# Two PSUM bank sets for the relation-table build, and a reordered one-hot and message loop on the vector engine

A Trainium2 kernel in raw Bass, reviewed for correctness before it was run.

## The reference

~~~python
import numpy as np
import jax
import jax.numpy as jnp
def _softmax(x, axis=-1):
    return jax.nn.softmax(x, axis=axis)
def _gelu(x):
    return jax.nn.gelu(x, approximate=True)
def _silu(x):
    return jax.nn.silu(x)
def _sigmoid(x):
    return jax.nn.sigmoid(x)
def _layernorm(x, axis=-1, eps=1e-05):
    m = jnp.mean(x, axis=axis, keepdims=True)
    v = jnp.var(x, axis=axis, keepdims=True)
    return (x - m) / jnp.sqrt(v + eps)
def _scatter_add(tgt, idx, src, axis=0):
    return tgt.at[idx].add(src)
def _segment_sum(src, seg, n):
    return jax.ops.segment_sum(src, seg, n)
kernel_name = 'mk_gnn_preln_d4_gnn_r8_634df8'
def setup_inputs(seed: int=0):
    np.random.seed(seed)
    _w = jnp.asarray
    def _rec_inputs():
        import jax
        import jax.numpy as jnp
        _gk = jax.random.key(seed)
        x = -0.0005121 + 1.001 * jax.random.normal(jax.random.fold_in(_gk, 1), (6250, 64), jnp.float32)
        src = jax.random.randint(jax.random.fold_in(_gk, 2), (200000,), 0, 6250, jnp.int32)
        dst = jax.random.randint(jax.random.fold_in(_gk, 3), (200000,), 0, 6250, jnp.int32)
        _o = jnp.argsort(dst, stable=True)
        src = src[_o]
        dst = dst[_o]
        edge_attr_48 = 5.93493e-05 + 1.00006 * jax.random.normal(jax.random.fold_in(_gk, 13), (200000, 48), jnp.float32)
        edge_attr_64 = -8.62073e-06 + 0.999901 * jax.random.normal(jax.random.fold_in(_gk, 14), (200000, 64), jnp.float32)
        edge_type_16 = jax.random.randint(jax.random.fold_in(_gk, 16), (200000,), 0, 16, jnp.int32)
        return (x, src, dst, edge_attr_48, edge_attr_64, edge_type_16)
    x, src, dst, edge_attr_48, edge_attr_64, edge_type_16 = _rec_inputs()
    def _L0_gnn_setup():
        import jax, jax.numpy as jnp
        import numpy as np
        N_NODES = 6250
        N_EDGES = 62500
        IN_DIM = 64
        OUT_DIM = 64
        NUM_RELS = 16
        key = jax.random.key(seed)
        ks = jax.random.split(key, 8)
        h = jax.random.normal(ks[0], (N_NODES, IN_DIM), dtype=jnp.float32)
        he = jax.random.normal(ks[1], (N_EDGES, IN_DIM), dtype=jnp.float32)
        src = jax.random.randint(ks[2], (N_EDGES,), 0, N_NODES)
        dst = jax.random.randint(ks[3], (N_EDGES,), 0, N_NODES)
        rel = jax.random.randint(ks[4], (N_EDGES,), 0, NUM_RELS)
        W_shared = jax.random.normal(ks[5], (OUT_DIM, IN_DIM), dtype=jnp.float32) * (2.0 / (IN_DIM + OUT_DIM)) ** 0.5
        W_attn = jax.random.normal(ks[6], (1, 3 * OUT_DIM), dtype=jnp.float32) * (2.0 / (3 * OUT_DIM + 1)) ** 0.5
        W_rel = jax.random.normal(ks[7], (NUM_RELS, IN_DIM, OUT_DIM), dtype=jnp.float32) * (2.0 / (IN_DIM + OUT_DIM)) ** 0.5
        return {'h': h, 'he': he, 'src': src, 'dst': dst, 'rel': rel, 'W_shared': W_shared, 'W_attn': W_attn, 'W_rel': W_rel}
    _L0_gnn_all = _L0_gnn_setup()
    _L0_gnn_in = {k: v for k, v in _L0_gnn_all.items() if k in ('W_shared', 'W_attn', 'W_rel')}
    del _L0_gnn_all
    def _L1_gnn_setup():
        import jax, jax.numpy as jnp
        import numpy as np
        N_NODES = 12500
        N_EDGES = 156250
        D_FEAT = 64
        def _aggregate(x, src, dst, num_nodes):
            return jax.ops.segment_sum(x[src], dst, num_segments=num_nodes)
        key = jax.random.key(seed)
        kx, ke = jax.random.split(key)
        x = jax.random.normal(kx, (N_NODES, D_FEAT), dtype=jnp.float32)
        edge_index = jax.random.randint(ke, (2, N_EDGES), 0, N_NODES, dtype=jnp.int64)
        return {'x': x, 'edge_index': edge_index}
    _L1_gnn_all = _L1_gnn_setup()
    _L1_gnn_in = {k: v for k, v in _L1_gnn_all.items() if k in ()}
    del _L1_gnn_all
    def _L2_gnn_setup():
        import jax, jax.numpy as jnp
        import numpy as np
        N_NODES = 6250
        def _gcn_conv(x, W, b, src, dst, dinv, n):
            h = x @ W
            norm = dinv[src] * dinv[dst]
            msg = h[src] * norm[:, None]
            out = jax.ops.segment_sum(msg, dst, num_segments=n)
            return out + b
        key = jax.random.key(seed)
        ks = jax.random.split(key, 10)
        n, e, cin, chid = (N_NODES, 75000, 64, 128)
        x = jax.random.normal(ks[0], (n, cin), dtype=jnp.float32)
        edge_index = jax.random.randint(ks[1], (2, e), 0, n, dtype=jnp.int64)
        def glorot(k, fi, fo):
            s = jnp.sqrt(6.0 / (fi + fo)).astype(jnp.float32)
            return jax.random.uniform(k, (fi, fo), jnp.float32, -s, s)
        return {'x': x, 'edge_index': edge_index, 'W1': glorot(ks[2], cin, chid), 'b1': jnp.zeros((chid,), jnp.float32), 'W2': glorot(ks[3], chid, cin), 'b2': jnp.zeros((cin,), jnp.float32), 'W3': glorot(ks[4], cin, chid), 'b3': jnp.zeros((chid,), jnp.float32), 'W4': glorot(ks[5], chid, cin), 'b4': jnp.zeros((cin,), jnp.float32)}
    _L2_gnn_all = _L2_gnn_setup()
    _L2_gnn_in = {k: v for k, v in _L2_gnn_all.items() if k in ('W1', 'b1', 'W2', 'b2', 'W3', 'b3', 'W4', 'b4')}
    del _L2_gnn_all
    def _L3_gnn_setup():
        import jax, jax.numpy as jnp
        import numpy as np
        N_NODES = 12500
        N_EDGES = 200000
        NODE_D = 64
        EDGE_D = 48
        U_D = 32
        N_GRAPHS = 64
        HIDDEN = 128
        OUT_D = 64
        IN_D = NODE_D + EDGE_D + U_D
        key = jax.random.key(seed)
        ks = jax.random.split(key, 10)
        x = jax.random.normal(ks[0], (N_NODES, NODE_D), dtype=jnp.float32)
        edge_index = jax.random.randint(ks[1], (2, N_EDGES), 0, N_NODES, dtype=jnp.int64)
        edge_attr = jax.random.normal(ks[2], (N_EDGES, EDGE_D), dtype=jnp.float32)
        u = jax.random.normal(ks[3], (N_GRAPHS, U_D), dtype=jnp.float32)
        batch = jnp.sort(jax.random.randint(ks[4], (N_NODES,), 0, N_GRAPHS, dtype=jnp.int64))
        W1 = jax.random.normal(ks[5], (IN_D, HIDDEN), dtype=jnp.float32) / np.sqrt(IN_D)
        b1 = jnp.zeros((HIDDEN,), dtype=jnp.float32)
        W2 = jax.random.normal(ks[6], (HIDDEN, HIDDEN), dtype=jnp.float32) / np.sqrt(HIDDEN)
        b2 = jnp.zeros((HIDDEN,), dtype=jnp.float32)
        W3 = jax.random.normal(ks[7], (HIDDEN, OUT_D), dtype=jnp.float32) / np.sqrt(HIDDEN)
        b3 = jnp.zeros((OUT_D,), dtype=jnp.float32)
        return {'x': x, 'edge_index': edge_index, 'edge_attr': edge_attr, 'u': u, 'batch': batch, 'W1': W1, 'b1': b1, 'W2': W2, 'b2': b2, 'W3': W3, 'b3': b3}
    _L3_gnn_all = _L3_gnn_setup()
    _L3_gnn_in = {k: v for k, v in _L3_gnn_all.items() if k in ('u', 'W1', 'b1', 'W2', 'b2', 'W3', 'b3')}
    del _L3_gnn_all
    return {'x': x, 'src': src, 'dst': dst, 'edge_attr_48': edge_attr_48, 'edge_attr_64': edge_attr_64, 'edge_type_16': edge_type_16, 'L0_gnn_W_shared': _L0_gnn_in['W_shared'], 'L0_gnn_W_attn': _L0_gnn_in['W_attn'], 'L0_gnn_W_rel': _L0_gnn_in['W_rel'], 'L2_gnn_W1': _L2_gnn_in['W1'], 'L2_gnn_b1': _L2_gnn_in['b1'], 'L2_gnn_W2': _L2_gnn_in['W2'], 'L2_gnn_b2': _L2_gnn_in['b2'], 'L2_gnn_W3': _L2_gnn_in['W3'], 'L2_gnn_b3': _L2_gnn_in['b3'], 'L2_gnn_W4': _L2_gnn_in['W4'], 'L2_gnn_b4': _L2_gnn_in['b4'], 'L3_gnn_u': _L3_gnn_in['u'], 'L3_gnn_W1': _L3_gnn_in['W1'], 'L3_gnn_b1': _L3_gnn_in['b1'], 'L3_gnn_W2': _L3_gnn_in['W2'], 'L3_gnn_b2': _L3_gnn_in['b2'], 'L3_gnn_W3': _L3_gnn_in['W3'], 'L3_gnn_b3': _L3_gnn_in['b3']}
def reference(x, src, dst, edge_attr_48, edge_attr_64, edge_type_16, L0_gnn_W_shared, L0_gnn_W_attn, L0_gnn_W_rel, L2_gnn_W1, L2_gnn_b1, L2_gnn_W2, L2_gnn_b2, L2_gnn_W3, L2_gnn_b3, L2_gnn_W4, L2_gnn_b4, L3_gnn_u, L3_gnn_W1, L3_gnn_b1, L3_gnn_W2, L3_gnn_b2, L3_gnn_W3, L3_gnn_b3):
    import jax
    import jax.numpy as jnp
    def _L0_gnn_ref(h, he, src, dst, rel, W_shared, W_attn, W_rel):
        import jax, jax.numpy as jnp
        import numpy as np
        N_NODES = 6250
        N_EDGES = 62500
        IN_DIM = 64
        OUT_DIM = 64
        NUM_RELS = 16
        Z = h @ W_shared.T
        ze = he @ W_shared.T
        Wa_s, Wa_e, Wa_d = jnp.split(W_attn, 3, axis=1)
        a = Z[src] @ Wa_s.T + ze @ Wa_e.T + Z[dst] @ Wa_d.T
        H_all = jnp.einsum('ni,rio->nro', h, W_rel)
        msg = H_all[src, rel] * a
        out = jax.ops.segment_sum(msg, dst, num_segments=N_NODES)
        return jax.nn.relu(out)
    def _L1_gnn_ref(x, edge_index):
        import jax, jax.numpy as jnp
        import numpy as np
        N_NODES = 12500
        N_EDGES = 156250
        D_FEAT = 64
        def _aggregate(x, src, dst, num_nodes):
            return jax.ops.segment_sum(x[src], dst, num_segments=num_nodes)
        num_nodes = x.shape[0]
        src, dst = (edge_index[0], edge_index[1])
        h = _aggregate(x, src, dst, num_nodes)
        h = jax.nn.relu(h)
        h = _aggregate(h, src, dst, num_nodes)
        return h
    def _L2_gnn_ref(x, edge_index, W1, b1, W2, b2, W3, b3, W4, b4):
        import jax, jax.numpy as jnp
        import numpy as np
        N_NODES = 6250
        def _gcn_conv(x, W, b, src, dst, dinv, n):
            h = x @ W
            norm = dinv[src] * dinv[dst]
            msg = h[src] * norm[:, None]
            out = jax.ops.segment_sum(msg, dst, num_segments=n)
            return out + b
        n = x.shape[0]
        loop = jnp.arange(n, dtype=edge_index.dtype)
        src = jnp.concatenate([edge_index[0], loop])
        dst = jnp.concatenate([edge_index[1], loop])
        deg = jax.ops.segment_sum(jnp.ones_like(dst, dtype=x.dtype), dst, num_segments=n)
        dinv = jnp.where(deg > 0, jax.lax.rsqrt(deg), 0.0)
        x_l1 = jax.nn.relu(_gcn_conv(x, W1, b1, src, dst, dinv, n))
        x_l2 = jax.nn.relu(_gcn_conv(x_l1, W2, b2, src, dst, dinv, n))
        x_l1_td = jax.nn.relu(_gcn_conv(x_l2, W3, b3, src, dst, dinv, n)) + x_l1
        x_out = jax.nn.relu(_gcn_conv(x_l1_td, W4, b4, src, dst, dinv, n)) + x
        return x_out
    def _L3_gnn_ref(x, edge_index, edge_attr, u, batch, W1, b1, W2, b2, W3, b3):
        import jax, jax.numpy as jnp
        import numpy as np
        N_NODES = 12500
        N_EDGES = 200000
        NODE_D = 64
        EDGE_D = 48
        U_D = 32
        N_GRAPHS = 64
        HIDDEN = 128
        OUT_D = 64
        IN_D = NODE_D + EDGE_D + U_D
        n = x.shape[0]
        seg = edge_index[0]
        sums = jax.ops.segment_sum(edge_attr, seg, num_segments=n)
        cnt = jax.ops.segment_sum(jnp.ones((edge_attr.shape[0],), edge_attr.dtype), seg, num_segments=n)
        v_e = sums / jnp.maximum(cnt, 1.0)[:, None]
        comb = jnp.concatenate([x, v_e, u[batch]], axis=1)
        h = jax.nn.relu(comb @ W1 + b1)
        h = jax.nn.relu(h @ W2 + b2)
        return h @ W3 + b3
    edge_index = jnp.stack([src, dst])
    batch0 = jnp.zeros((6250,), jnp.int32)
    h = jnp.maximum(_layernorm(x, axis=-1), 0.0)
    x = x + _L0_gnn_ref(h, edge_attr_64, src, dst, edge_type_16, L0_gnn_W_shared, L0_gnn_W_attn, L0_gnn_W_rel)
    h = jnp.maximum(_layernorm(x, axis=-1), 0.0)
    x = x + _L1_gnn_ref(h, edge_index)
    h = jnp.maximum(_layernorm(x, axis=-1), 0.0)
    x = x + _L2_gnn_ref(h, edge_index, L2_gnn_W1, L2_gnn_b1, L2_gnn_W2, L2_gnn_b2, L2_gnn_W3, L2_gnn_b3, L2_gnn_W4, L2_gnn_b4)
    h = jnp.maximum(_layernorm(x, axis=-1), 0.0)
    x = x + _L3_gnn_ref(h, edge_index, edge_attr_48, L3_gnn_u, batch0, L3_gnn_W1, L3_gnn_b1, L3_gnn_W2, L3_gnn_b2, L3_gnn_W3, L3_gnn_b3)
    return x
_drawn_inputs = setup_inputs
def setup_inputs(seed=0):
    import zlib
    import numpy as np
    out = dict(_drawn_inputs(seed))
    spreads = {'L2_gnn_b1': (0.0, 0.8),
     'L2_gnn_b2': (0.0, 2.0),
     'L2_gnn_b3': (0.0, 2.0),
     'L2_gnn_b4': (0.0, 2.0),
     'L3_gnn_b1': (0.0, 2.0),
     'L3_gnn_b2': (0.0, 2.0),
     'L3_gnn_b3': (0.0, 2.0)}
    factors = {'edge_attr_48': 8.0,
     'L2_gnn_W1': 8.0,
     'L2_gnn_W2': 8.0,
     'L2_gnn_W3': 8.0,
     'L2_gnn_W4': 8.0,
     'L3_gnn_u': 8.0,
     'L3_gnn_W1': 8.0,
     'L3_gnn_W2': 8.0,
     'L3_gnn_W3': 8.0}
    for name, (base, spread) in spreads.items():
        noise = np.random.default_rng([zlib.crc32(name.encode()), seed]).standard_normal(out[name].shape)
        drawn = base * np.exp(spread * noise) if base else spread * noise
        out[name] = jnp.asarray(drawn.astype(out[name].dtype))
    for name, factor in factors.items():
        out[name] = (out[name] * factor).astype(out[name].dtype)
    return out
~~~

## The kernel before

This version passed the check below.

Parts that the change does not touch are left out, as marked.

~~~python
import concourse.bass as bass
from concourse import mybir
from contextlib import ExitStack, contextmanager
N = 6250
E = 200000
D = 64
D48 = 48
R = 16
HID = 128
P = 128
BT = 4
NB = -(-N // (BT * P))
NT = NB * BT
NP = NT * P
NROW = NP + P
PAD_NODE = N + 50
K = 4
K3 = 2 * K
NC = -(-E // (P * K)) * K
ROUNDS = NC // K
NC3 = -(-E // (P * K3)) * K3
ROUNDS3 = NC3 // K3
ET = -(-NC // P)
NCT = ET * P
FULL = E // P
TAIL = E - FULL * P
EPS = 1e-5
SRC_T = -(-N // P)
GN = 16
NG = -(-N // GN)
CG = 6
A_SPLIT = 25
GW = SRC_T * GN
HG = 16
NH = -(-NG // HG)
COUNT_MAX = 16.0
RING = 32
LAG = 3
AHEAD = 5
TG = P // GN
assert NG == ROUNDS and NH % 2 == 1 and RING == TG * K
class Chain:
    def __init__(self, eng, sem):
        self.eng, self.sem = eng, sem
        self.base, self.i, self.per, self.k = 0, None, 0, 0
    def link(self, ins):
        ins.then_inc(self.sem, 1)
        self.k += 1
        at = self.base + self.k
        self.eng.wait_ge(self.sem, at if self.i is None else self.i * self.per + at)
    @contextmanager
    def over(self, trips, per):
        self.base, self.k = self.base + self.k, 0
        with self.eng.Fori(0, trips) as i:
            self.i, self.per = i, per
            yield i
        assert self.k == per, (self.k, per)
        self.base, self.i, self.k = self.base + per * trips, None, 0
def build(nc, A, out):
    f32, f16, i32, i16, f8 = mybir.dt.float32, mybir.dt.float16, mybir.dt.int32, mybir.dt.int16, mybir.dt.float8e4
    ALU, ACT, AX = mybir.AluOpType, mybir.ActivationFunctionType, mybir.AxisListType
    ctx = ExitStack()
    with ctx:
        def sb(name, shape, dt=f32):
            return ctx.enter_context(nc.sbuf_tensor(name, shape, dt))
        def sem(name):
            return ctx.enter_context(nc.semaphore(name))
        def dram(name, shape, dt=f32):
            return nc.dram_tensor(name, shape, dt, kind="Internal").ap()
        bank = [ctx.enter_context(nc.psum_tensor(f"bank{i}", [P, 512], f32)) for i in range(8)]
# ... lines 71 to 99 left out
        U = sb("U", [P, NT, D])
        G = sb("G", [P, NT, D])
# ... lines 102 to 159 left out
        RW = 2 * D + 1
# ... lines 161 to 188 left out
        S = {}
# ... lines 190 to 206 left out
        HE_ROUNDS = FULL // 16
        HE_REST = FULL - HE_ROUNDS * 16
        NODE_TAIL = N - (N // P) * P
        WHOLE = N // P
# ... lines 211 to 220 left out
        PASSES = [("l0", 2 * D + 1, "dst")] + [(f"agg{j}", D, "dst") for j in range(6)] + [("l3", D48 + 1, "src")]
        FAMILY = ["l0"] + ["agg"] * 6 + ["l3"]
        BEFORE = [0] + list(range(6)) + [0]
        DEPTH = [K] * 7 + [K3]
        COUNT = [NC] * 7 + [NC3]
# ... lines 226 to 232 left out
        def _(sp):
            for dst_ap, src_ap in small:
                sp.dma_start(dst_ap, src_ap, allow_slow_non_contiguous=True).then_inc(s("small_loaded"), 16)
            sp.wait_ge(s("memset_done"), 1)
            sp.dma_start(x[:, 0:WHOLE, :], A["x"][0:WHOLE * P, :].rearrange("(t p) d -> p t d", p=P)).then_inc(s("x_loaded"), 16)
# ... lines 238 to 247 left out
            sp.wait_ge(s("chunks_ready"), 1)
            sp.dma_start(starts_dram.rearrange("(t p) -> p t", p=P), first_chunk_i[:], allow_slow_non_contiguous=True).then_inc(s("starts_out"), 16)
            sp.wait_ge(s("starts_out"), 16)
            sp.dma_start(starts[:], starts_dram.rearrange("(a n) -> a n", a=1)).then_inc(s("starts_in"), 16)
# ... lines 252 to 270 left out
            rest2 = HE_REST - 8
            sp.dma_start(he[1][:, 0:rest2, :], he_piece(HE_ROUNDS * 16 + 8, rest2)).then_inc(s("he_loaded1"), 16)
            sp.dma_start(he[1][0:TAIL, rest2, :], A["edge_attr_64"][FULL * P:E, :]).then_inc(s("he_loaded1"), 16)
            for r in range(HE_ROUNDS * 2, ROUNDS3 - 1):
                for k in range(0, K3, K):
                    l3_edges(r, k)
            c = (ROUNDS3 - 1) * K3
            sp.wait_ge(s("l3_comb_done"), c + K)
            sp.dma_start(raw3_all[0:TAIL, FULL - c, 0:D48], A["edge_attr_48"][FULL * P:E, :]).then_inc(s("edges_tail"), 16)
            sp.wait_ge(s("edges_tail"), 16)
            sp.dma_start(raw3_all[:, 0:FULL - c, 0:D48], A["edge_attr_48"][c * P:FULL * P, :].rearrange("(c p) d -> p c d", p=P)) \
                .then_inc(s("edges_loaded0"), 16)
            sp.sem_inc(s("edges_loaded1"), 16)
            with sp.Fori(0, NB) as b:
                for q in range(BT):
                    sp.wait_ge(s("rel_staged"), b * BT + q + 1)
                    sp.dma_start(rel_table[bass.ds((b * BT + q) * P * R, P * R), :].rearrange("(p r) d -> p r d", r=R),
                                 rel_stage[q % 2]).then_inc(s(f"rel_stored{q % 2}"), 16)
            sp.wait_ge(s("rel_stored0"), 16 * NT // 2)
            sp.wait_ge(s("rel_stored1"), 16 * NT // 2)
            sp.sem_inc(s("rel_ready"), 1)
            def load_sums(j):
                name, fam, b = PASSES[j][0], FAMILY[j], BEFORE[j]
                for k in range(DEPTH[j]):
                    sp.wait_ge(s(f"{fam}_scattered{k}"), 16 * (COUNT[j] // DEPTH[j]) * (b + 1))
                for k in range(DEPTH[j]):
                    rows = node_rows(sums(j)[k])
                    if name == "l0":
                        pieces = [(ld[0], rows[:, :, 0:D]), (ld[1], rows[:, :, D:2 * D]), (ldc[:], rows[:, :, 2 * D])]
                    elif name == "l3":
                        pieces = [(ld[k % 2][:, :, 0:D48], rows[:, :, 0:D48]), (ldc[:], rows[:, :, D48])]
# ... lines 302 to 307 left out
                    for buf, view in pieces:
                        sp.dma_start(buf, view, allow_slow_non_contiguous=True).then_inc(s(f"{fam}_loaded{k % 2}"), 16)
                sp.wait_ge(s(f"{fam}_read"), b * K + DEPTH[j])
            sp.wait_ge(s("flag1_ready"), 1)
# ... lines 312 to 323 left out
            for a in range(6):
                sp.wait_ge(s("u_ready"), a + 1)
                with sp.If(flag2):
                    def half(at_row, slot, used, n=HG):
                        sp.wait_ge(s("half_mm"), used)
                        sp.dma_start(half_words[slot][:, 0:n * GW // 4].rearrange("p (g f) -> p g f", g=n), adjacency[bass.ds(at_row, n * P), :].rearrange("(g p) f -> p g f", p=P)) \
# ... lines 330 to 350 left out
        def _(pool):
# ... lines 352 to 398 left out
            pool.wait_ge(s("rel_ready"), 1)
            def gather_round(r, q, half):
                pool.wait_ge(s("summed"), r + (TG - AHEAD))
                pool.wait_ge(s(f"ring_in{q % 2}"), half * (16 * K))
                pool.tensor_copy(ring_idx[q % 2], rel_f[:, bass.ds(r * K, K)]).then_inc(s("ring_idx"), 1)
                pool.wait_ge(s("ring_idx"), r + 1)
# ... lines 405 to 426 left out
        def _(act):
# ... lines 428 to 456 left out
            def store_counts(g, q):
                act.wait_ge(s("summed"), g + (1 + TG))
                act.wait_ge(s("counts_stored"), g * 16)
                act.sem_inc(s("act_turn"), 1)
                w0 = A_SPLIT * GN
                b0, b1 = (bank[n] for n in count_bank[q % 2])
                act.copy(count_stage[:, 0:w0], b0[:, 0:w0], saturate=False)
                act.copy(count_stage[:, w0:GW], b1[:, 0:GW - w0], saturate=False)
                act.wait_ge(s("counts_read"), g + 1)
                act.activation(over_junk[:, 0:w0], b0[:, 0:w0], ACT.Relu, bias=minus_max[:], accum_out=over[:, bass.ds(g * 2, 1)])
                act.activation(over_junk[:, w0:GW], b1[:, 0:GW - w0], ACT.Relu, bias=minus_max[:],
                               accum_out=over[:, bass.ds(g * 2 + 1, 1)]).then_inc(s("counts_read"), 1)
                act.wait_ge(s("counts_read"), g + 2)
                act.dma_start(adjacency[bass.ds(g * P, P), :], count_words).then_inc(s("counts_stored"), 16)
            edge_pass(7)
            for k in range(K3):
                act.wait_ge(s(f"l3_scattered{k}"), 16 * ROUNDS3)
            rstd(1)
            with act.Fori(0, NB) as b:
                act.wait_ge(s("h_T"), b + 1)
                act.copy(hT[:], bank[0][0:D, :]).then_inc(s("hT_ready"), 1)
                for q in range(BT):
                    act.wait_ge(s("rel_mm"), b * BT + q + 1)
                    act.wait_ge(s(f"rel_stored{q % 2}"), (b * 2 + q // 2) * 16)
                    for half in range(2):
                        ins = act.copy(rel_stage[q % 2][:, half * 8:half * 8 + 8, D:2 * D],
                                       bank[1 + half][:, :].rearrange("p (r o) -> p r o", o=D))
                    ins.then_inc(s("rel_h"), 1)
            act.wait_ge(s("flag1_ready"), 1)
            flag1 = act.value_load(flags[0:1, 0:1], min_val=0, max_val=1)
            with act.If(flag1):
                def tile_out(t):
                    tile = bass.ds(t, 1)
                    act.copy(G[:, tile, :], bank[6][:, 0:D].unsqueeze(1))
                    act.copy(U[:, tile, :], bank[6][:, D:2 * D].unsqueeze(1))
                    act.copy(cnt[:, tile], bank[6][:, 2 * D:2 * D + 1]).then_inc(s("tile_out"), 1)
                with act.Fori(0, NG // TG) as b:
                    for q in range(TG):
                        store_counts(b * TG + q, q)
                    tile_out(b)
                for g in range(NG // TG * TG, NG):
                    store_counts(g, g)
                tile_out(NG // TG)
                act.wait_ge(s("tile_out"), NG // TG + 1)
                act.wait_ge(s("counts_stored"), NG * 16)
                act.sem_inc(s("adjacency_ready"), 1)
# ... lines 503 to 549 left out
                act.activation(xs[:], bank[2][:], ACT.Relu, bias=m_c1[:]).then_inc(s("mlp_h1"), 1)
                act.wait_ge(s("mlp_mm2"), b + 1)
                act.activation(xs2, bank[3][:], ACT.Relu, bias=m_b2[:]).then_inc(s("mlp_h2"), 1)
        @block.vector
        def _(v):
            ch = Chain(v, s("dve_chain"))
            link = lambda ins: chains[-1].link(ins)
            chains = [ch]
            fast = Chain(v, s("dve_fast_chain"))
            slow = Chain(v, s("dve_slow_chain"))
            v.sem_inc(s("he_free"), 2)
            v.sem_inc(s("dup_done"), K)
            for fam in ("l0", "agg", "l3"):
                v.sem_inc(s(f"{fam}_same_ready"), 2)
            v.sem_inc(s("acc_read"), 2)
            v.memset(verdict[:], 0)
            for t in (zeros[:], x[:], z, dup["src"], dup["dst"], he[0], he[1], idx_stage):
                v.memset(t, 0)
            for k in range(K):
                v.memset(raw[k][:], 1.0)
            link(v.memset(eps[:], EPS))
            v.memset(idx_stage[:, ET - 1, :], PAD_NODE).then_inc(s("memset_done"), 1)
            groups = [(g, min(4, ET - g * 4)) for g in range(-(-ET // 4))]
            done = 0
            for n, (tab, pad) in enumerate(((src_f, None), (dst_f, None), (rel_f, None))):
                v.wait_ge(s("idx_loaded"), 48 * (n + 1))
                if n:
                    v.wait_ge(s("idx_T"), len(groups) * n)
                v.tensor_copy(idx_f, idx_stage).then_inc(s("idx_cast"), 1)
                if n == 1:
                    v.wait_ge(s("idx_cast"), 2)
                    smaller = ld_all[:, 0:ET * (P - 1)].rearrange("p (t c) -> p t c", t=ET)
                    link(v.tensor_tensor(smaller, idx_f[:, :, 1:P], idx_f[:, :, 0:P - 1], ALU.is_lt))
                    link(v.tensor_reduce(verdict[:, 0:1], smaller, axis=AX.XY, op=ALU.add))
                for g, w in groups:
                    v.wait_ge(s("idx_T"), len(groups) * n + g + 1)
                    link(v.tensor_copy(tab[:, g * 512:g * 512 + w * P], bank[g][:, 0:w * P]))
            link(v.tensor_scalar(rel_f, rel_f, float(R - 1), None, ALU.min))
            link(v.scalar_tensor_tensor(rel_f, src_f[:], float(R), rel_f, ALU.mult, ALU.add))
            for name, tab in (("src", src_f), ("dst", dst_f)):
                hi, lo = key16[name]
                tmp = idx_stage.rearrange("p t c -> p (t c)")
                tmpf = idx_f.rearrange("p t c -> p (t c)")
# ... lines 593 to 595 left out
                link(v.tensor_copy(lo[:], tmpf))
                link(v.tensor_tensor(hi[:], tab[:], tmpf, ALU.subtract))
            v.tensor_copy(scratch[0][:, 0:1], dst_f[:, 0:1]).then_inc(s("keys_ready"), 1)
            rows = [ld_all[:, NT * D + m * NCT:NT * D + (m + 1) * NCT] for m in range(2)]
# ... lines 600 to 656 left out
            def edge_round(j, i):
# ... lines 658 to 671 left out
                def message(k):
                    v.wait_ge(s(f"l0_gathered{k}"), i * 16 + 16)
                    v.scalar_tensor_tensor(raw[k][:, 0:D], raw[k][:, D:2 * D], z[:, bass.ds(i * K + k, 1)],
                                           raw[k][:, 0:D], ALU.mult, ALU.add).then_inc(s("message_ready"), 1)
                def targets(k):
                    part = slice(k - K + 1, k + 1)
# ... lines 678 to 681 left out
                    for m in range(k - K + 1, k + 1):
                        v.wait_ge(s(f"l3_scattered{m}"), i * 16)
                    v.tensor_tensor(l3_idx[:, part], keys, apart3[:, part], ALU.subtract).then_inc(s("l3_idx_ready"), 1)
                for k in range(n):
                    same_rows(k)
# ... lines 687 to 692 left out
            def sum_tables(j):
                name, fam, b = PASSES[j][0], FAMILY[j], BEFORE[j]
                for k in range(DEPTH[j]):
# ... lines 696 to 699 left out
                        ops = [(G[:, :, 0:D48], ld[k % 2][:, :, 0:D48]), (cnt[:], ldc[:])]
                    else:
                        ops = [(G[:], ld[k % 2])]
                    for acc, part in ops:
                        link(v.tensor_copy(acc, part) if k == 0 else v.tensor_tensor(acc, acc, part, ALU.add))
                    v.sem_inc(s(f"{fam}_read"), 1)
            def edge_pass(j):
                with v.Fori(0, ROUNDS) as i:
                    edge_round(j, i)
                sum_tables(j)
            def one_hots(g, q):
                first = v.value_load(starts[0:1, bass.ds(g, 1)], min_val=0, max_val=NC)
                v.wait_ge(s("summed"), g + (TG - 1))
                six = bass.ds(first, CG)
                base = minus_base[:, bass.ds(g, 1)]
                v.scalar_tensor_tensor(dst_in[q % 2], minus_group[:, six], base, key16["dst"][1][:, six], ALU.is_equal, ALU.mult)
                link(v.scalar_tensor_tensor(lo_in[q % 2], minus_group[:, six], base, key16["src"][1][:, six], ALU.is_equal, ALU.mult))
                v.tensor_tensor(dst_hot[q % 2], io128f[:].unsqueeze(1).to_broadcast([P, CG, P]),
                                dst_in[q % 2].unsqueeze(2).to_broadcast([P, CG, P]), ALU.is_equal)
                v.tensor_tensor(lo_hot[q % 2], io128[:].unsqueeze(1).to_broadcast([P, CG, P]),
                                lo_in[q % 2].unsqueeze(2).to_broadcast([P, CG, P]), ALU.is_equal)
                for k in range(CG):
                    ins = v.tensor_scalar(pair_hot[q % 2][:, k, :], count_key[:].rearrange("p a b -> p (a b)"), pair_key[:, bass.ds(first + k, 1)],
                                          base, ALU.subtract, ALU.is_equal)
                ins.then_inc(s("hot_ready"), 1)
            def power_of_two(t):
                link(v.tensor_scalar(t, t, 1e-30, None, ALU.max))
                link(v.tensor_scalar(t.bitcast(i32), t.bitcast(i32), 0x7F800000, None, ALU.bitwise_and))
            def split_rows(a):
                link(v.tensor_reduce(top2[:, 0, :], U[:, 0:SRC_T, :].rearrange("p t d -> p d t"), axis=AX.X, op=ALU.max,
                                     apply_absolute_value=True))
                link(v.tensor_copy(top2[:, 1, :], top2[:, 0, :]))
                v.sem_inc(s("top_ready"), 1)
                v.wait_ge(s("top_T"), a + 1)
                link(v.tensor_reduce(feature_top[:], bank[7][:, 0:P], axis=AX.X, op=ALU.max))
                power_of_two(feature_top[:])
                link(v.tensor_scalar(feature_top[:], feature_top[:], 2.0 ** -14, None, ALU.mult))
                link(v.tensor_scalar(unscale[:], twice[:], feature_top[:], None, ALU.mult))
                link(v.reciprocal(feature_inv[:], feature_top[:]))
                link(v.tensor_scalar(diag[:], ident[:], feature_inv[:], None, ALU.mult))
                v.sem_inc(s("diag_ready"), 1)
                v.wait_ge(s("scale_row_mm"), a + 1)
                link(v.tensor_copy(scale_row[:], bank[7][:, 0:D]))
                scaled = G[:, 0:SRC_T, :]
                link(v.tensor_tensor(scaled, U[:, 0:SRC_T, :], scale_row[:].unsqueeze(1).to_broadcast([P, SRC_T, D]), ALU.mult))
                link(v.tensor_copy(x16[:, :, 0:D], scaled))
                link(v.tensor_tensor(x16[:, :, D:2 * D], scaled, x16[:, :, 0:D], ALU.subtract))
                link(v.memset(G[:, 2 * NH:NT, :], 0))
                v.sem_inc(s("x16_ready"), 1)
            def agg(a):
                with v.If(flag2):
                    chains.append(fast)
                    split_rows(a)
                    def acc_copy(m, slot):
                        v.wait_ge(s("half_mm"), m + 3)
                        v.wait_ge(s("half_fin"), m + 1)
                        return v.tensor_copy(accT[slot][:], bank[slot][:, 0:HG * GN])
                    with v.Fori(0, NH // 2) as i:
                        for q in range(2):
# ... lines 759 to 764 left out
                    v.wait_ge(s("half_out"), NH * (a + 1) + 2)
                    chains.pop()
                with v.Else():
                    chains.append(slow)
                    edge_pass(a + 1)
                    chains.pop()
            with ch.over(HE_ROUNDS, 2 + 8) as i:
                for q in range(2):
# ... lines 773 to 777 left out
                edge_round(7, r)
            v.wait_ge(s("l3_idx_ready"), 2 * ROUNDS3)
            v.wait_ge(s("x_loaded"), 32)
            layernorm(1).then_inc(s("h_ready"), 1)
            v.wait_ge(s("small_loaded"), 16 * len(small))
            v.wait_ge(s("v_cols_ready"), 1)
            link(v.tensor_copy(v_sd[:, 0:1], v_cols[:, 0:1]))
            v.tensor_copy(v_sd[:, 1:2], v_cols[:, 2:3]).then_inc(s("v_sd_ready"), 1)
            v.wait_ge(s("h_ready"), 1)
            with ch.over(NB, 2 * BT) as b:
                v.wait_ge(s("h_T"), b)
                v.tensor_copy(stgh[:], h[:, bass.ds(b * BT, BT), :]).then_inc(s("h_staged"), 1)
                for q in range(BT):
                    v.wait_ge(s("rel_mm"), b * BT + q + 1)
                    v.wait_ge(s("rel_h"), b * BT + q + 1)
                    link(v.tensor_copy(s12[:, bass.ds(b * BT + q, 1), :], bank[3][:, 0:2].unsqueeze(1)))
                    link(v.tensor_tensor(rel_stage[q % 2][:, :, 0:D], rel_stage[q % 2][:, :, D:2 * D],
                                         s12[:, bass.ds(b * BT + q, 1), 0:1].to_broadcast([P, R, D]), ALU.mult))
                    v.sem_inc(s("rel_staged"), 1)
            v.wait_ge(s("starts_in"), 16)
            flag1 = v.value_load(flags[0:1, 0:1], min_val=0, max_val=1)
            with v.If(flag1):
                chains.append(fast)
                src_hi, src_lo = key16["src"]
                link(v.scalar_tensor_tensor(pair_key, src_hi[:], 512.0 / P, dst_f[:], ALU.mult, ALU.add))
                for lo in (src_lo, key16["dst"][1]):
                    link(v.tensor_scalar(lo[:], lo[:], 1.0, None, ALU.add))
                v.wait_ge(s("rel_ready"), 1)
                for t, value in ((ring, 1.0), (G[:, SRC_T:NT, :], 0.0), (U[:, SRC_T:NT, :], 0.0), (cnt[:, SRC_T:NT], 0.0)):
                    link(v.memset(t, value))
                v.sem_inc(s("ring_ready"), 1)
                node_i = flat3(G)[:, 0:NCT].bitcast(i32)
                link(v.tensor_copy(node_i, dst_f[:]))
                link(v.tensor_scalar(node_i, node_i, -GN, None, ALU.bitwise_and))
                link(v.tensor_copy(minus_group, node_i))
                link(v.tensor_scalar(minus_group, minus_group, -1.0, None, ALU.mult))
                def message_round(r, q, half):
                    v.wait_ge(s(f"ring_in{q % 2}"), half * (16 * K) + 16 * K)
                    for k in range(K):
                        row = ring[:, q * K + k, :]
                        v.scalar_tensor_tensor(row[:, 0:D], row[:, D:2 * D], z[:, bass.ds(r * K + k, 1)], row[:, 0:D], ALU.mult, ALU.add)
                for r in range(LAG):
                    message_round(r, r, r // 2)
                with fast.over(NG // TG, TG) as b:
                    for q in range(TG):
                        message_round(b * TG + (q + LAG), (q + LAG) % TG, b * (TG // 2) + (q + LAG) // 2)
                        one_hots(b * TG + q, q)
                for g in range(NG // TG * TG, NG):
                    if g + LAG < ROUNDS:
                        message_round(g + LAG, (g + LAG) % TG, (g + LAG) // 2)
                    one_hots(g, g)
                v.wait_ge(s("adjacency_ready"), 1)
                link(v.tensor_reduce(over_sum[:], over, axis=AX.X, op=ALU.add))
                for lo in (src_lo, key16["dst"][1]):
                    link(v.tensor_scalar(lo[:], lo[:], 1.0, None, ALU.subtract))
                v.sem_inc(s("over_ready"), 1)
                v.wait_ge(s("over_mm"), 1)
                link(v.tensor_scalar(flags[:, 1:2], bank[7][0:1, 0:1], 0.5, None, ALU.is_lt))
                chains.pop()
            with v.Else():
                chains.append(slow)
                dup_dst = dup["dst"]
                link(v.memset(dup_dst, 0))
                with v.Fori(0, ROUNDS) as i:
                    for k in range(K):
                        v.wait_ge(s("dup_row"), i * K + k + 1)
                        col = bass.ds(i * K + k, 1)
                        v.wait_ge(s("dup_done"), i * K + k + 3)
                        v.scalar_tensor_tensor(scratch[k % 2][:], bank[k][:, 0:P], dst_f[:, col], before[:],
                                               ALU.is_equal, ALU.mult, accum_out=dup_dst[:, col]).then_inc(s("dup_done"), 1)
                v.wait_ge(s("dup_done"), K + NC)
                tmpf = idx_f.rearrange("p t c -> p (t c)")
                link(v.tensor_scalar(tmpf, dst_f[:], discard_row[:], None, ALU.subtract))
                link(v.tensor_scalar(dup_dst, dup_dst, 1.0, None, ALU.min))
                link(v.tensor_tensor(tmpf, tmpf, dup_dst, ALU.mult))
                link(v.tensor_tensor(dst_first[:], dst_f[:], tmpf, ALU.subtract))
                v.sem_inc(s("dst_first_ready"), 1)
                with v.Fori(0, ROUNDS) as i:
                    edge_round(0, i)
                sum_tables(0)
                link(v.memset(flags[:, 1:2], 0))
                chains.pop()
            v.sem_inc(s("flag2_ready"), 1)
            flag2 = v.value_load(flags[0:1, 1:2], min_val=0, max_val=1)
# ... lines 862 to 877 left out
            link(v.reciprocal(dinv[:], dinv[:]))
            v.tensor_tensor(U[:], h[:], stat(dinv), ALU.mult).then_inc(s("u_ready"), 1)
            def gcn_sum(j):
                v.wait_ge(s("u_ready"), j)
# ... lines 882 to 884 left out
            def dense(n):
                with ch.over(NB, 1 - n) as b:
# ... lines 887 to 893 left out
                    else:
                        v.tensor_tensor(xs[:], xs[:], hid_T[:, blk], ALU.add).then_inc(s("dense_x"), 1)
                    v.wait_ge(s("dense_mm2"), b + 1 + n * NB)
                    v.tensor_tensor(U[:, bass.ds(b * BT, BT), :], bank[2][:, 0:BT * D].rearrange("p (t d) -> p t d", d=D),
                                    dinv[:, bass.ds(b * BT, BT)].unsqueeze(2).to_broadcast([P, BT, D]),
                                    ALU.mult).then_inc(s("dense_u"), 1)
                v.wait_ge(s("dense_u"), (n + 1) * NB)
                v.sem_inc(s("u_ready"), 1)
# ... lines 902 to 905 left out
            link(v.tensor_scalar(G[:], G[:], 0.0, None, ALU.max))
            v.tensor_tensor(U[:], G[:], stat(dinv), ALU.mult).then_inc(s("u_ready"), 1)
            gcn_sum(5).then_inc(s("g_ready"), 1)
            dense(1)
# ... lines 910 to 919 left out
            v.tensor_tensor(ld[0][:, :, 0:D48], G[:, :, 0:D48], cnt[:].unsqueeze(2).to_broadcast([P, NT, D48]),
                            ALU.mult).then_inc(s("ve_ready"), 1)
            v.wait_ge(s("ve_ready"), 1)
            with ch.over(NB, 1) as b:
# ... lines 924 to 928 left out
                v.tensor_tensor(G[:, blk, :], bank[4][:, 0:BT * D].rearrange("p (t d) -> p t d", d=D), x[:, blk, :],
                                ALU.add).then_inc(s("mlp_y"), 1)
            v.wait_ge(s("mlp_y"), NB)
            v.tensor_tensor(G[:], G[:], m_b3[:].unsqueeze(1).to_broadcast([P, NT, D]), ALU.add).then_inc(s("out_ready"), 1)
        @block.tensor
        def _(pe):
# ... lines 935 to 941 left out
            pe.matmul(bank[4][0:D, 0:3], w_shared[:], w_attn[:], start=True, stop=True)
            pe.matmul(bank[5][:, 0:D], w_attn[:, 1:2].to_broadcast([D, P]), w_shared[:], start=True, stop=True).then_inc(s("ve_mm"), 1)
            groups = [(g, min(4, ET - g * 4)) for g in range(-(-ET // 4))]
            for n in range(3):
# ... lines 946 to 958 left out
            pe.wait_ge(s("verdict_ready"), 1)
            pe.matmul(bank[7][:, 0:1], ones[:], verdict[:, 3:4], start=True, stop=True).then_inc(s("verdict_mm"), 1)
            pe.wait_ge(s("v_cols_ready"), 1)
            def key_row(dst_bank, name, col):
# ... lines 963 to 965 left out
            def edge_round(j, i):
# ... lines 967 to 970 left out
                c1 = [i * n + k + 1 + b * NC for k in range(n)]
                def row(k):
                    pe.wait_ge(s(f"{fam}_same_ready"), c1[k])
                    key_row(bank[k % 2], key, bass.ds(i * n + k, 1)).then_inc(s(f"{fam}_key_row"), 1)
                def combine(k):
# ... lines 976 to 984 left out
                    pe.matmul(bank[2 + k % 2][:, 0:width], same3[k] if name == "l3" else same[k][:], src_buf[k][:, 0:width],
                              start=True, stop=True).then_inc(s(f"{fam}_comb_done"), 1)
                row(0)
                row(1)
                for k in range(n):
                    combine(k)
                    if k + 2 < n:
                        row(k + 2)
            def edge_pass(j):
                with pe.Fori(0, COUNT[j] // DEPTH[j]) as i:
                    edge_round(j, i)
            edge_pass(7)
            pe.wait_ge(s("l3_comb_ready"), NC3 + 2)
            pe.wait_ge(s("v_sd_ready"), 1)
            with pe.Fori(0, NB) as b:
                pe.wait_ge(s("h_staged"), b + 1)
                pe.wait_ge(s("hT_ready"), b)
                pe.sem_inc(s("pe_turn"), 1)
                for q in range(BT):
                    ins = pe.transpose(bank[0][0:D, q * P:q * P + P], stgh[:, q, :], ident[:])
                ins.then_inc(s("h_T"), 1)
                pe.wait_ge(s("hT_ready"), b + 1)
                for q in range(BT):
                    pe.wait_ge(s("rel_staged"), b * BT + q)
                    tile = hT[:, q * P:q * P + P]
                    pe.matmul(bank[1][:], tile, w_rel[:, 0:8, :].rearrange("i r o -> i (r o)"), start=True, stop=True)
                    pe.matmul(bank[2][:], tile, w_rel[:, 8:16, :].rearrange("i r o -> i (r o)"), start=True, stop=True)
                    pe.matmul(bank[3][:, 0:2], tile, v_sd[:], start=True, stop=True).then_inc(s("rel_mm"), 1)
            pe.wait_ge(s("rel_staged"), NT)
            def sum_group(g, q, last):
                first = pe.value_load(starts[0:1, bass.ds(g, 1)], min_val=0, max_val=NC)
                pe.wait_ge(s("hot_ready"), g + 1)
                pe.wait_ge(s("counts_read"), g)
                b0, b1 = (bank[n] for n in count_bank[q % 2])
                w0 = A_SPLIT * GN
                for k in range(CG):
                    pe.matmul(b0[:, 0:w0], lo_hot[q % 2][:, k, :], pair_hot[q % 2][:, k, 0:w0], start=k == 0, stop=k == CG - 1)
                    pe.matmul(b1[:, 0:GW - w0], lo_hot[q % 2][:, k, :], pair_hot[q % 2][:, k, w0:GW], start=k == 0, stop=k == CG - 1)
                for k in range(CG):
                    ins = pe.matmul(bank[6][:, 0:RW], dst_hot[q % 2][:, k, :], ring[:, bass.ds((first + k) & (RING - 1), 1), :].rearrange("p a w -> p (a w)"),
                                    start=q == 0 and k == 0, stop=last and k == CG - 1)
                ins.then_inc(s("summed"), 1)
            pe.wait_ge(s("flag1_ready"), 1)
            flag1 = pe.value_load(flags[0:1, 0:1], min_val=0, max_val=1)
            with pe.If(flag1):
                pe.wait_ge(s("starts_in"), 16)
                with pe.Fori(0, NG // TG) as b:
                    pe.wait_ge(s("tile_out"), b)
                    for q in range(TG):
                        sum_group(b * TG + q, q, q == TG - 1)
                pe.wait_ge(s("tile_out"), NG // TG)
                for g in range(NG // TG * TG, NG):
                    sum_group(g, g % TG, g == NG - 1)
                pe.wait_ge(s("over_ready"), 1)
                pe.matmul(bank[7][:, 0:1], ones[:], over_sum[:], start=True, stop=True).then_inc(s("over_mm"), 1)
            with pe.Else():
                with pe.Fori(0, ROUNDS) as i:
                    for k in range(K):
                        pe.wait_ge(s("dup_done"), i * K + k + 1)
                        key_row(bank[k], "dst", bass.ds(i * K + k, 1)).then_inc(s("dup_row"), 1)
                pe.wait_ge(s("dst_first_ready"), 1)
                edge_pass(0)
            pe.wait_ge(s("flag2_ready"), 1)
            flag2 = pe.value_load(flags[0:1, 1:2], min_val=0, max_val=1)
            def agg(a):
                with pe.If(flag2):
                    pe.wait_ge(s("top_ready"), a + 1)
                    pe.transpose(bank[7][:, 0:P], top2[:].rearrange("p m d -> p (m d)"), ident[:]).then_inc(s("top_T"), 1)
                    pe.wait_ge(s("diag_ready"), a + 1)
                    pe.matmul(bank[7][:, 0:D], ones[0:D, :], diag[0:D, 0:D], start=True, stop=True).then_inc(s("scale_row_mm"), 1)
                    pe.wait_ge(s("x16_ready"), a + 1)
                    def multiply(m, slot, loads, n=HG):
# ... lines 1057 to 1086 left out
            def dense(n, wa, wb):
                with pe.Fori(0, NB) as b:
# ... lines 1089 to 1095 left out
                    pe.wait_ge(s("dense_vT"), at)
                    pe.matmul(bank[1][:], wa[:], vT[:], start=True, stop=True).then_inc(s("dense_mm1"), 1)
                    pe.wait_ge(s("dense_x"), at)
                    pe.wait_ge(s("dense_u"), b + n * NB)
# ... lines 1100 to 1106 left out
            agg(5)
            pe.matmul(bank[0][:, 0:1], m_w1u[:], m_u[:], start=True, stop=True).then_inc(s("u_bias_mm"), 1)
            pe.wait_ge(s("c1_ready"), 1)
            with pe.Fori(0, NB) as b:
# ... lines 1111 to 1119 left out
                pe.matmul(bank[2][:], m_w1x[:], vT[:], start=True, stop=False)
                pe.matmul(bank[2][:], m_w1e[:], veT, start=False, stop=True).then_inc(s("mlp_mm1"), 1)
                pe.wait_ge(s("mlp_h1"), b + 1)
                pe.matmul(bank[3][:], m_w2[:], xs[:], start=True, stop=True).then_inc(s("mlp_mm2"), 1)
                pe.wait_ge(s("mlp_h2"), b + 1)
                pe.wait_ge(s("mlp_y"), b)
# ... lines 1126 to 1128 left out
_INS = ["x", "src", "dst", "edge_attr_48", "edge_attr_64", "edge_type_16", "L0_gnn_W_shared", "L0_gnn_W_attn", "L0_gnn_W_rel",
        "L2_gnn_W1", "L2_gnn_b1", "L2_gnn_W2", "L2_gnn_b2", "L2_gnn_W3", "L2_gnn_b3", "L2_gnn_W4", "L2_gnn_b4",
        "L3_gnn_u", "L3_gnn_W1", "L3_gnn_b1", "L3_gnn_W2", "L3_gnn_b2", "L3_gnn_W3", "L3_gnn_b3"]
def kernel(**inputs):
# ... lines 1133 to 1138 left out
    for name in _INS:
        a = _np.ascontiguousarray(inputs[name])
        arrays[f"in_{name}"] = a
        aps[name] = nc.dram_tensor(f"in_{name}", a.shape, _mybir.dt.from_np(a.dtype), kind="ExternalInput").ap()
    out = nc.dram_tensor("out_0", (N, D), _mybir.dt.float32, kind="ExternalOutput").ap()
# ... lines 1144 to 1147 left out
~~~

## The change

The change removes two stalls. In the relation-table build, TensorE alternates between banks 1–3 and banks 4–6, so the matmuls of one tile run while ScalarE and VectorE drain the previous tile; one credit on `rel_staged` lets it run a tile ahead. In the counting loop, `Chain.link` is split into `post` and `settle`, so the six `pair_hot` compares fill the wait for `lo_in`. The messages of round g+LAG now follow the one-hots of group g, and their last instruction announces both through `hot_ready`.

~~~diff
--- before.py
+++ after.py
@@ -43,10 +43,14 @@
     def __init__(self, eng, sem):
         self.eng, self.sem = eng, sem
         self.base, self.i, self.per, self.k = 0, None, 0, 0
     def link(self, ins):
+        self.post(ins)
+        self.settle()
+    def post(self, ins):
         ins.then_inc(self.sem, 1)
         self.k += 1
+    def settle(self):
         at = self.base + self.k
         self.eng.wait_ge(self.sem, at if self.i is None else self.i * self.per + at)
     @contextmanager
     def over(self, trips, per):
@@ -282,9 +286,9 @@
                 .then_inc(s("edges_loaded0"), 16)
             sp.sem_inc(s("edges_loaded1"), 16)
             with sp.Fori(0, NB) as b:
                 for q in range(BT):
-                    sp.wait_ge(s("rel_staged"), b * BT + q + 1)
+                    sp.wait_ge(s("rel_staged"), b * BT + q + 2)
                     sp.dma_start(rel_table[bass.ds((b * BT + q) * P * R, P * R), :].rearrange("(p r) d -> p r d", r=R),
                                  rel_stage[q % 2]).then_inc(s(f"rel_stored{q % 2}"), 16)
             sp.wait_ge(s("rel_stored0"), 16 * NT // 2)
             sp.wait_ge(s("rel_stored1"), 16 * NT // 2)
@@ -479,9 +483,9 @@
                     act.wait_ge(s("rel_mm"), b * BT + q + 1)
                     act.wait_ge(s(f"rel_stored{q % 2}"), (b * 2 + q // 2) * 16)
                     for half in range(2):
                         ins = act.copy(rel_stage[q % 2][:, half * 8:half * 8 + 8, D:2 * D],
-                                       bank[1 + half][:, :].rearrange("p (r o) -> p r o", o=D))
+                                       bank[1 + 3 * (q % 2) + half][:, :].rearrange("p (r o) -> p r o", o=D))
                     ins.then_inc(s("rel_h"), 1)
             act.wait_ge(s("flag1_ready"), 1)
             flag1 = act.value_load(flags[0:1, 0:1], min_val=0, max_val=1)
             with act.If(flag1):
@@ -561,8 +565,9 @@
             v.sem_inc(s("dup_done"), K)
             for fam in ("l0", "agg", "l3"):
                 v.sem_inc(s(f"{fam}_same_ready"), 2)
             v.sem_inc(s("acc_read"), 2)
+            v.sem_inc(s("rel_staged"), 1)
             v.memset(verdict[:], 0)
             for t in (zeros[:], x[:], z, dup["src"], dup["dst"], he[0], he[1], idx_stage):
                 v.memset(t, 0)
             for k in range(K):
@@ -711,18 +716,19 @@
                 first = v.value_load(starts[0:1, bass.ds(g, 1)], min_val=0, max_val=NC)
                 v.wait_ge(s("summed"), g + (TG - 1))
                 six = bass.ds(first, CG)
                 base = minus_base[:, bass.ds(g, 1)]
-                v.scalar_tensor_tensor(dst_in[q % 2], minus_group[:, six], base, key16["dst"][1][:, six], ALU.is_equal, ALU.mult)
-                link(v.scalar_tensor_tensor(lo_in[q % 2], minus_group[:, six], base, key16["src"][1][:, six], ALU.is_equal, ALU.mult))
-                v.tensor_tensor(dst_hot[q % 2], io128f[:].unsqueeze(1).to_broadcast([P, CG, P]),
-                                dst_in[q % 2].unsqueeze(2).to_broadcast([P, CG, P]), ALU.is_equal)
-                v.tensor_tensor(lo_hot[q % 2], io128[:].unsqueeze(1).to_broadcast([P, CG, P]),
-                                lo_in[q % 2].unsqueeze(2).to_broadcast([P, CG, P]), ALU.is_equal)
+                q = q % 2
+                v.scalar_tensor_tensor(dst_in[q], minus_group[:, six], base, key16["dst"][1][:, six], ALU.is_equal, ALU.mult)
+                chains[-1].post(v.scalar_tensor_tensor(lo_in[q], minus_group[:, six], base, key16["src"][1][:, six], ALU.is_equal, ALU.mult))
                 for k in range(CG):
-                    ins = v.tensor_scalar(pair_hot[q % 2][:, k, :], count_key[:].rearrange("p a b -> p (a b)"), pair_key[:, bass.ds(first + k, 1)],
-                                          base, ALU.subtract, ALU.is_equal)
-                ins.then_inc(s("hot_ready"), 1)
+                    v.tensor_scalar(pair_hot[q][:, k, :], count_key[:].rearrange("p a b -> p (a b)"), pair_key[:, bass.ds(first + k, 1)],
+                                    base, ALU.subtract, ALU.is_equal)
+                chains[-1].settle()
+                v.tensor_tensor(dst_hot[q], io128f[:].unsqueeze(1).to_broadcast([P, CG, P]),
+                                dst_in[q].unsqueeze(2).to_broadcast([P, CG, P]), ALU.is_equal)
+                return v.tensor_tensor(lo_hot[q], io128[:].unsqueeze(1).to_broadcast([P, CG, P]),
+                                       lo_in[q].unsqueeze(2).to_broadcast([P, CG, P]), ALU.is_equal)
             def power_of_two(t):
                 link(v.tensor_scalar(t, t, 1e-30, None, ALU.max))
                 link(v.tensor_scalar(t.bitcast(i32), t.bitcast(i32), 0x7F800000, None, ALU.bitwise_and))
             def split_rows(a):
@@ -789,9 +795,9 @@
                 v.tensor_copy(stgh[:], h[:, bass.ds(b * BT, BT), :]).then_inc(s("h_staged"), 1)
                 for q in range(BT):
                     v.wait_ge(s("rel_mm"), b * BT + q + 1)
                     v.wait_ge(s("rel_h"), b * BT + q + 1)
-                    link(v.tensor_copy(s12[:, bass.ds(b * BT + q, 1), :], bank[3][:, 0:2].unsqueeze(1)))
+                    link(v.tensor_copy(s12[:, bass.ds(b * BT + q, 1), :], bank[3 + 3 * (q % 2)][:, 0:2].unsqueeze(1)))
                     link(v.tensor_tensor(rel_stage[q % 2][:, :, 0:D], rel_stage[q % 2][:, :, D:2 * D],
                                          s12[:, bass.ds(b * BT + q, 1), 0:1].to_broadcast([P, R, D]), ALU.mult))
                     v.sem_inc(s("rel_staged"), 1)
             v.wait_ge(s("starts_in"), 16)
@@ -814,19 +820,21 @@
                 def message_round(r, q, half):
                     v.wait_ge(s(f"ring_in{q % 2}"), half * (16 * K) + 16 * K)
                     for k in range(K):
                         row = ring[:, q * K + k, :]
-                        v.scalar_tensor_tensor(row[:, 0:D], row[:, D:2 * D], z[:, bass.ds(r * K + k, 1)], row[:, 0:D], ALU.mult, ALU.add)
+                        ins = v.scalar_tensor_tensor(row[:, 0:D], row[:, D:2 * D], z[:, bass.ds(r * K + k, 1)], row[:, 0:D], ALU.mult, ALU.add)
+                    return ins
                 for r in range(LAG):
                     message_round(r, r, r // 2)
                 with fast.over(NG // TG, TG) as b:
                     for q in range(TG):
-                        message_round(b * TG + (q + LAG), (q + LAG) % TG, b * (TG // 2) + (q + LAG) // 2)
                         one_hots(b * TG + q, q)
+                        message_round(b * TG + (q + LAG), (q + LAG) % TG, b * (TG // 2) + (q + LAG) // 2).then_inc(s("hot_ready"), 1)
                 for g in range(NG // TG * TG, NG):
+                    ins = one_hots(g, g)
                     if g + LAG < ROUNDS:
-                        message_round(g + LAG, (g + LAG) % TG, (g + LAG) // 2)
-                    one_hots(g, g)
+                        ins = message_round(g + LAG, (g + LAG) % TG, (g + LAG) // 2)
+                    ins.then_inc(s("hot_ready"), 1)
                 v.wait_ge(s("adjacency_ready"), 1)
                 link(v.tensor_reduce(over_sum[:], over, axis=AX.X, op=ALU.add))
                 for lo in (src_lo, key16["dst"][1]):
                     link(v.tensor_scalar(lo[:], lo[:], 1.0, None, ALU.subtract))
@@ -1006,12 +1014,13 @@
                 pe.wait_ge(s("hT_ready"), b + 1)
                 for q in range(BT):
                     pe.wait_ge(s("rel_staged"), b * BT + q)
                     tile = hT[:, q * P:q * P + P]
-                    pe.matmul(bank[1][:], tile, w_rel[:, 0:8, :].rearrange("i r o -> i (r o)"), start=True, stop=True)
-                    pe.matmul(bank[2][:], tile, w_rel[:, 8:16, :].rearrange("i r o -> i (r o)"), start=True, stop=True)
-                    pe.matmul(bank[3][:, 0:2], tile, v_sd[:], start=True, stop=True).then_inc(s("rel_mm"), 1)
-            pe.wait_ge(s("rel_staged"), NT)
+                    b1, b2, b3 = (bank[n + 3 * (q % 2)] for n in (1, 2, 3))
+                    pe.matmul(b1[:], tile, w_rel[:, 0:8, :].rearrange("i r o -> i (r o)"), start=True, stop=True)
+                    pe.matmul(b2[:], tile, w_rel[:, 8:16, :].rearrange("i r o -> i (r o)"), start=True, stop=True)
+                    pe.matmul(b3[:, 0:2], tile, v_sd[:], start=True, stop=True).then_inc(s("rel_mm"), 1)
+            pe.wait_ge(s("rel_staged"), NT + 1)
             def sum_group(g, q, last):
                 first = pe.value_load(starts[0:1, bass.ds(g, 1)], min_val=0, max_val=NC)
                 pe.wait_ge(s("hot_ready"), g + 1)
                 pe.wait_ge(s("counts_read"), g)
~~~

## The check

The check is the build for the chip, then a run in the instruction-level simulator with its race detector on. The run must end, and the outputs must be finite and agree with the reference within bounds. The ways it can end:

A. it passes
B. a data race: two accesses to the same memory (SBUF, PSUM or DRAM) that nothing orders, a PSUM bank conflict among them
C. a semaphore race: a wait that different increments can meet, or an increment or clear that is not ordered with a wait and can change what the wait sees
D. deadlock or hang: instructions wait on each other for ever, whether the build finds the cycle, the simulator stops, or the run times out
E. NaN or inf turns up in an output or on the way
F. wrong values: finite, but they differ from the reference by more than the check allows
G. a read of memory that was never written or still holds another tile's data, or an access out of bounds
H. the build refuses the kernel: no space, an operand or instruction that the hardware rules do not allow, or a check of the builder such as low-precision accumulation
I. the chip stops the program with an error

## The review, before the run

**Credit on `rel_staged`.** VectorE adds 1 at the start and 1 per tile, so the total is 1 + 52 = 53.
- SP waits for `b * BT + q + 2`, meaning tile n itself is staged. Its largest value is 48 + 3 + 2 = 53, which is reached.
- TensorE waits for `b * BT + q`, which now means tiles up to n−2 are staged.
- The closing wait of `NT + 1` is 53, so every tile is drained before `sum_group` writes bank 6 or the count banks.
- Only VectorE increments this semaphore, in program order.

**Banks 1–6.** Tile n overwrites the banks of tile n−2.
- Staging of n−2 follows VectorE's wait on `rel_h`, so ScalarE's two copies are done. It also follows the linked `s12` copy, so bank 3 or 6 has been read.
- All three engines choose the same bank. TensorE uses `n + 3 * (q % 2)`, ScalarE `1 + 3 * (q % 2) + half`, VectorE `3 + 3 * (q % 2)`. BT is even, so parity continues across blocks.
- Engines overlapping on adjacent tiles are in different banks.

**Earlier tenants of banks 4–6.** Banks 4 and 5 held the attention products. TensorE waits for `v_cols_ready`, and its first rel matmul follows `h_staged`, which VectorE raises only after the `he` rounds and the layernorm. No use of bank 6 before the rel loop is visible. A reader on VectorE would be ordered the same way. Part of the setup code is not shown, so this is the largest remaining doubt.

**`rel_stage`, `hT`, `stgh`, bank 0.** ScalarE still waits for `rel_stored` of its parity before refilling. The next block's transposes need `h_staged`, raised after all four tiles of the block are staged. These are safe.

**`post` and `settle`.** There is one post per `one_hots`, so eight per trip, and `assert self.k == per` holds with `per` = TG. No other post falls between a post and its settle, so the awaited value is that of `lo_in`. `dst_in` is the preceding instruction on the same queue. `pair_hot` reads neither, so moving it ahead of the wait is sound.

**One-hot buffers.** Writes to `pair_hot`, `dst_hot` and `lo_hot` at group g follow the wait for `summed` at g + 7. With the apparent initial value of 8, that means group g−2 has been summed. `dst_in` and `lo_in` are rewritten two groups later, past another settle.

**`hot_ready`.** There are 48·8 = 384 increments in the loop and 7 in the tail, so 391 for waits up to 391. In the loop the increment is on the last message instruction, after all one-hots. For g = 388..390 there is no message and it is on `lo_hot`, now the last one-hot write. As before, TensorE sees messages through round g+3. The old code also relied on an increment covering earlier instructions of the same queue.

**Ring and deadlock.** `one_hots(g)` needs sum g−2, which needs `hot_ready` of g−1, already given. Message g+3 needs gather g+3, which needs only g−2 sums complete. No cycle arises. During sum g VectorE can now reach only message g+4, where it could reach g+5 before, so ring exposure shrinks. Gather admission is untouched.

**Names and scope.** `q = q % 2` is local to `one_hots`. The locals `b1, b2, b3` in the TensorE block would matter only if hidden code there used the same names; the visible biases are called `m_b2` and `m_b3`.

**Numerics and layout.** Operands, dtypes and shapes are unchanged. Each rel matmul still fills at most one 512-column fp32 bank.

**Least trust:** bank 6, and banks 4 and 5, at the first odd tile of the rel loop, because their earlier readers are partly out of sight.

Chances: A 89%, B 4%, C 2%, D 2%, E 0.5%, F 1%, G 0.5%, H 0.8%, I 0.2%.

Forecast: A

## The result

The version passed the check.

## Which parts matter

Each of these was run through the same check:

- the change without its part at lines 286 to 483 (from `sp.wait_ge(s("rel_staged"), b * BT + q + 1)`) of the kernel before: read memory that it had not written, or went out of bounds ("RuntimeError: Attempt to read data for sbuf tensor ld_all (id: 39) accessed memory that's partially uninitialized")
- the change without its part at lines 565 to 565 (from `v.memset(verdict[:], 0)`) of the kernel before: deadlocked ("DeadlockException: Deadlock detected! / simulate(): machine quiescent with 9 timeline(s) still parked — deadlock: /   core 0 I-10757: parked on SemWait { wait: SyncWait { sync_type: semaphore, id: 118, ant_name: Some("rel_staged"), wait_mode: sem_ge_reg, wait_value: None, wait_reg: Some("SP_tmp_253") }, receive_overhead_ns: 0 }")
- the change without its part at lines 823 to 1013 (from `message_round(b * TG + (q + LAG), (q + LAG) % TG, b * (TG // 2) + (q +`) of the kernel before: failed with a data race ("PsumBankConflict: PSUM bank conflict (core 0): Activation READ(bank1) and the earlier PE WRITE(bank1) both use PSUM bank 1, partitions 0-31, and nothing orders them: the earlier instruction is PE instruction #4762 and engine Activation is only synchronized with PE instructions through #4761. Two engines may not access one 2048-byte PSUM bank within the same 32-partition quadrant at the same time, reads included and whether or not their bytes overlap (here partitions 0-127 on PE and 0-127 on Activation): the bank is one single-ported RAM per partition and")

## Why

The pass rests on two independent halves. The runs with a part left out decide most of the first and almost nothing of the second.

**The credit.** `v.sem_inc(s("rel_staged"), 1)` shifts every count on that semaphore by one. NB is 13 and BT is 4, so VectorE stages 52 tiles and the total is 53.

SP's wait became `b * BT + q + 2`, so tile n is still stored only after tile n is staged. The last trip asks for 48 + 3 + 2 = 53. TensorE's closing wait is `NT + 1`, also 53. TensorE's wait `b * BT + q` kept its text, and so now means "tile n−2 is staged". That is the one tile of run-ahead.

Without the credit the run deadlocked, with a register-valued wait on `rel_staged` parked on SP. VectorE's increment follows each tile's multiply, and 52 is all it gives. SP's last wait comes before its last store and before `sp.sem_inc(s("rel_ready"), 1)`. SP therefore waits for a 53rd increment that VectorE does not have, and engines that wait for `rel_ready` cannot go on. The message names one of nine parked timelines.

Without the SP and ScalarE edits, SP's old `+ 1` is met for the first tile by the credit alone. The run stopped on a partially uninitialized read of `ld_all`. That fits a store of an unfilled `rel_stage`. That `rel_stage` lies in `ld_all`, and which instruction read it, is inferred.

**The second bank set.** Run-ahead is legal only because tile n uses other banks than tile n−1. TensorE uses `n + 3 * (q % 2)`, ScalarE `1 + 3 * (q % 2) + half`, VectorE `3 + 3 * (q % 2)`. BT is even, so parity holds across blocks.

Tile n reuses the banks of tile n−2. VectorE waits for `rel_h`, which sits on the second of ScalarE's two copies, before staging, so in queue order both copies are done. Its own `s12` copy is linked. The bare `v.sem_inc(s("rel_staged"), 1)` is sound because the `link` before it waits for the multiply.

The run whose TensorE part was left out kept the credit but wrote banks 1–3 every time. It failed with "Activation READ(bank1) and the earlier PE WRITE(bank1)", which is the overlap that the credit opens and the second set closes.

**`post` and `settle`.** Each `one_hots` posts once, so a trip of eight meets `per` = TG. The wait comes before `dst_hot` and `lo_hot`, which read `dst_in` and `lo_in`. The six `pair_hot` compares read neither. Settling after those two compares would leave them reading unwaited results; not run.

**`hot_ready`.** In the loop it sits on the last message instruction, after all one-hots. In the last three tail groups it sits on `lo_hot`. The count is 48·8 + 7 = 391, which matches waits up to `g + 1` = 391. Group g still waits for message g+3, where there is one, as before. Keeping `one_hots` without its own increment and dropping the new `.then_inc` would starve TensorE.

**Not settled.** The third left-out part also held the loop order, the tail and `NT + 1`, but it failed on bank 1 first, so these were not tested separately. The wrong banks on ScalarE in the first run were likewise hidden by the earlier failure. `post`/`settle` and the moved compares were not run alone. The pass shows that earlier users of banks 4–6 did no harm here, but no run isolates the line that orders them.

## On a chip

The simulator pass leaves open whether an increment on a later VectorE instruction also covers the one-hot writes before it on silicon; the code relies on that for `hot_ready`, and did before the change. The Trainium skill's VectorE page warns that the drain between instructions is not a data-visibility fence, though it describes a read on the same engine, not this cross-engine case. Nothing shown is a run on a chip.

## The review in hindsight

The forecast was right. The deciding step was counting `rel_staged` as 1 + 52 = 53 and checking each of its waits against that number, then checking that all three engines pick the same bank by `q % 2`. The left-out runs broke at those places: the missing credit deadlocked, the unshifted SP wait came with an uninitialized read, and TensorE kept on a single bank set gave a PSUM bank conflict.

The closer look at the second half also holds: one post per `one_hots`, 391 increments for 391 waits, and the observation that VectorE now reaches only message g+4 during sum g.

The place of least trust, the earlier tenants of banks 4–6, turned out harmless; with setup lines out of sight that caution was fair. One step was left unsaid. The increment of `rel_staged` is a bare `sem_inc`, and it proves that the multiply has finished only because the `link` before it waits. The review used the linked `s12` copy for the banks but did not make the same point for `rel_stage`.

## What to carry to other kernels

When a semaphore gets a starting credit, recount every wait on it. Some must rise by one to keep their meaning, some stay and so loosen, and the closing wait must equal the new total. A credit left out deadlocked here, and with the SP and ScalarE edits left out the run read unwritten memory.

Where the tiles cover all 128 partitions, as here, a credit that lets TensorE run a tile ahead needs a second set of PSUM banks, chosen by the same parity on every engine; with TensorE kept on one set the race detector reported a bank conflict. Where the increment is a bare semaphore instruction that is to signal finished work, check that a completion wait or an explicit drain stands before it, since the Trainium skill's PSUM page says that a sequencer-only increment is no completion signal.
